# A change to a kernel

A Trainium2 kernel in raw Bass. Each change is traced through the code before it is run; then its result is given, and at the end why.

## The inputs

From the reference program:

~~~python
kernel_name = 'mk_adj_resnorm_d4_adj_r2_64a9f6'
~~~

The reference program's inputs, by name, type and shape:

~~~text
x: float32 [64, 128, 128]
adj: int32 [64, 128, 128]
nodemask: float32 [64, 128]
L0_gnn_W_fwd: float32 [128, 128]
L0_gnn_W_bwd: float32 [128, 128]
L0_gnn_W_loop: float32 [128, 128]
L0_gnn_Wg_fwd: float32 [128, 128]
L0_gnn_Wg_bwd: float32 [128, 128]
L0_gnn_Wg_loop: float32 [128, 128]
L0_gnn_b_fwd: float32 [39, 128]
L0_gnn_b_bwd: float32 [39, 128]
L0_gnn_b_loop: float32 [1, 128]
L0_gnn_bg_fwd: float32 [39, 128]
L0_gnn_bg_bwd: float32 [39, 128]
L0_gnn_bg_loop: float32 [1, 128]
L1_gnn_W: float32 [128, 128]
L1_gnn_a_1: float32 [128, 1]
L1_gnn_a_2: float32 [128, 1]
L1_gnn_a_12: float32 [128, 128]
L1_gnn_W_1: float32 [128, 128]
L1_gnn_W_2: float32 [128, 128]
L2_gnn_Wq: float32 [128, 128]
L2_gnn_bq: float32 [128]
L2_gnn_Wk: float32 [128, 128]
L2_gnn_bk: float32 [128]
L2_gnn_Wv: float32 [128, 128]
L2_gnn_bv: float32 [128]
L2_gnn_Wo: float32 [128, 128]
L2_gnn_bo: float32 [128]
L3_gnn_W: float32 [128, 128]
L3_gnn_a: float32 [32]
~~~

## The kernel

This version passes the check below. Parts that the changes do not touch are left out, as marked.

~~~python
from contextlib import ExitStack
import concourse.bass as bass
from concourse import mybir
F32 = mybir.dt.float32
BF16 = mybir.dt.bfloat16
I32 = mybir.dt.int32
ALU = mybir.AluOpType
ACT = mybir.ActivationFunctionType
AX = mybir.AxisListType
GRAPHS, N, D = 64, 128, 128
LAYERS = 4
G = 4
BATCHES = GRAPHS // G
W = G * D
HEADS = 8
HD = D // HEADS
HP = 32
HQ = 4
ALPHA = 0.2
EPS = 1e-5
MASKED = -1e30
REL_LAST = 40
RELS = REL_LAST - 1
def need(eng, sem, value):
    if not isinstance(value, int) or value > 0:
        eng.wait_ge(sem, value)
def need_or(eng, sem, value, before, count):
    if isinstance(value, int) and value <= 0:
        eng.wait_ge(before, count)
# ... lines 30 to 36 stand in the diff
    return not isinstance(b, int) or 0 <= b < BATCHES
def every_batch(eng, body, before=False, after=0):
    for b in range(-1 if before else 0, BATCHES + after):
        body(b, b % 2, b // 2)
def later_layers(eng, layer1, layer2, layer3):
    every_batch(eng, layer1, before=True, after=1)
    for t in range(-4, 0):
        layer2(t)
    layer1(BATCHES + 1, 1, BATCHES // 2)
    two_layers(layer2, layer3)
def two_layers(layer2, layer3):
    for t in range(GRAPHS):
        layer2(t)
    for t in range(-AHEAD, GRAPHS + BEHIND):
        layer2(GRAPHS + AHEAD + t)
        layer3(t)
def build(nc, t, out):
    ctx = ExitStack()
    with ctx:
        def sb(name, shape, dt=F32):
            return ctx.enter_context(nc.sbuf_tensor(name, shape, dt))
        sems = {}
        def sem(name):
# ... lines 60 to 66 stand in the diff
        identf = sb("identf", [128, 128])
        identb = sb("identb", [128, 128], BF16)
        headmask = sb("headmask", [128, HEADS])
        sel1 = sb("sel1", [128, HEADS * 128], BF16)
        sel2 = sb("sel2", [128, HEADS * 128], BF16)
        neghalf = sb("neghalf", [128, G])
# ... lines 73 to 82 left out
        ones = sb("ones", [128, 128], BF16)
        minus_one = sb("minus_one", [128, 1])
        a_cols = sb("a_cols", [128, 2])
        qk_bias = sb("qk_bias", [128, 4])
        evenodd = sb("evenodd", [128, 2])
        bk2 = sb("bk2", [128, 2])
# ... lines 89 to 91 left out
        bo3 = sb("bo3", [128, W], BF16)
        bo_row = sb("bo_row", [128, D])
        a3_row = sb("a3_row", [128, 2 * HD])
# ... lines 95 to 102 left out
        qT_w = sb("qT_w", [128, 128])
        kT_w = sb("kT_w", [128, 128])
        vT_w = sb("vT_w", [128, 128])
        oT_w = sb("oT_w", [128, 128])
# ... lines 107 to 109 left out
        X = sb("X", [128, GRAPHS * D])
        mask1 = sb("mask1", [128, GRAPHS * N], BF16)
        mask2 = sb("mask2", [128, GRAPHS * N], BF16)
# ... lines 113 to 118 left out
        xT = [sb(f"xT{s}", [128, W]) for s in range(2)]
        yb = [sb(f"yb{s}", [128, W]) for s in range(4)]
# ... lines 121 to 135 left out
        z1 = [sb(f"z1{s}", [128, W]) for s in range(2)]
# ... lines 137 to 139 left out
        qT = [uT[s] for s in range(2)]
        arena = sb("arena", [128, 16 * W])
        adj = arena[:].bitcast(I32)
        P2 = [arena[:, cols(i, 2 * W)] for i in range(3)]
        pT2 = [arena[:, cols(3 + i, 2 * W)] for i in range(2)]
        kk = [arena[:, cols(5 + i, 2 * W)] for i in range(2)]
        on = [arena[:, cols(14 + i, W)] for i in range(2)]
        onT = y2[0]
        t3 = kk
        vx = [sb(f"vx{s}", [128, G * HEADS * HP]) for s in range(2)]
        nmx2 = [sb(f"nmx2{i}", [128, HEADS]) for i in range(2)]
        rd3 = [sb(f"rd3{i}", [128, HEADS]) for i in range(2)]
        oT = [sb(f"oT{i}", [128, 2 * N]) for i in range(2)]
        eT = [sb(f"eT{s}", [128, W], BF16) for s in range(2)]
        ep = sb("ep", [128, G * 128], BF16)
        block = ctx.enter_context(nc.Block())
        def v3(ap, a):
            return ap.rearrange("p (a c) -> p a c", a=a)
        def x_of(b):
            return X[:, bass.ts(b, W)]
        def adj_of(b):
            return adj[:, bass.ts(b, W)]
        def heads_of(mask, b, g):
            return mask[:, bass.ts(G * b + g, N)].unsqueeze(1).broadcast_to([128, HQ, N])
# ... lines 164 to 170 stand in the diff
            return len(prep) - 1
        add(hg_w["loop"][:, 0:D], nat["L0_gnn_W_loop"])
        p = add(gT["loop"][:], nat["L0_gnn_Wg_loop"])
        add(hg_w["loop"][:, D:2 * D], nat["L0_gnn_W_loop"], gT["loop"][:], p)
        first = len(prep)
        w1_at = add(w1T[:], nat["L1_gnn_W"])
        a12_at = add(a12T[:], nat["L1_gnn_a_12"])
        gT_at = {k: add(gT[k][:], nat[f"L0_gnn_Wg_{k}"]) for k in ("fwd", "bwd")}
        for k in ("fwd", "bwd"):
            add(hg_w[k][:, 0:D], nat[f"L0_gnn_W_{k}"])
        a12w_at = add(a12w[:], a12T[:], w1T[:], a12_at)
        add(qT_w[:], nat["L2_gnn_Wq"])
        add(kT_w[:], nat["L2_gnn_Wk"])
        add(vT_w[:], nat["L2_gnn_Wv"])
        oT_at = add(oT_w[:], nat["L2_gnn_Wo"])
        add(bil[:], w1T[:], a12w[:], a12w_at)
        bvo_at = add(bvo[:], qk_bias[:, 3:4].broadcast_to([128, 128]), oT_w[:], oT_at)
        add(wa1[:], w1T[:], a_cols[:, 0:1].broadcast_to([128, 128]), w1_at)
        add(wa2[:], w1T[:], a_cols[:, 1:2].broadcast_to([128, 128]), w1_at)
        for k in ("fwd", "bwd"):
            add(hg_w[k][:, D:2 * D], nat[f"L0_gnn_W_{k}"], gT[k][:], gT_at[k])
        def prep_copies(eng, copy, steps):
            for i in steps:
                dst = prep[i][0]
                eng.wait_ge(sem("prep_mm"), i + 1)
                copy(dst, bank[4 + i % 4][:, 0:dst.shape[-1]]).then_inc(sem("prep"), 1)
# ... lines 197 to 207 left out
        ga = sb("ga", [128, N], I32)[:]
        gaf, gxT = yb[0][:, 0:N], xT[0][:, 0:D]
        onehot = pT1[0][:, 0:2 * N]
        ghg, gvals = hg[0][:, 0:4 * D], vals[0][:, 0:2 * D]
        gbias = lk[0][:, 0:4 * D]
        gsum = arena[:, 0:GRAPHS * D]
        rel = sb("rel", [128, 1])
        gmv, gbn, gln = mv[0][:, 0:2], bn[0][:, 0:6], ln[0][:, 0:3]
        STEPS = GRAPHS * (RELS + 1)
        def if_general(eng, body):
            eng.wait_ge(sem("flag_set"), 1)
            value = eng.value_load(flag[0:1, 0:1], min_val=0, max_val=1)
# ... lines 220 to 226 stand in the diff
                step(g, g, True, 0)
            with eng.Fori(0, RELS) as r:
                if bias:
                    bias(r)
                with eng.Fori(0, GRAPHS) as g:
                    step(GRAPHS * (r + 1) + g, g, False, r)
        def general_sync(sp):
            def body(sp):
                def bias(r):
                    sp.wait_ge(sem("G_hg"), GRAPHS * (r + 1))
                    for i, n in enumerate(("b_fwd", "bg_fwd", "b_bwd", "bg_bwd")):
                        src = t[f"L0_gnn_{n}"][bass.ds(r, 1), :].rearrange("a d -> (a d)").partition_broadcast(128)
                        sp.dma_start(gbias[:, cols(i)], src).then_inc(sem("G_bias"), 16)
                def load(i, g, loop, r):
                    need(sp, sem("G_sum"), i)
                    sp.dma_start(gx, t["x"][bass.ds(g, 1)].rearrange("g n d -> (g n) d")).then_inc(sem("G_x"), 16)
                    sp.dma_start(ga, t["adj"][bass.ds(g, 1)].rearrange("g n d -> (g n) d")).then_inc(sem("G_adj"), 16)
                general_steps(sp, load, bias)
                def again(g):
                    sp.wait_ge(sem("G_sum"), STEPS)
                    need(sp, sem("G_y"), g)
                    sp.dma_start(gx, t["x"][bass.ds(g, 1)].rearrange("g n d -> (g n) d")).then_inc(sem("G_x"), 16)
                    sp.wait_ge(sem("G_norm"), g + 1)
                    sp.dma_start(X[:, bass.ts(g, D)], xg[:]).then_inc(sem("G_kept"), 16)
                again(0)
# ... lines 252 to 257 stand in the diff
            nc.vector.tensor_reduce(toprow[:], bank[7][0:1, 0:128], AX.X, ALU.max).then_inc(sem("top_set"), 1)
            dve.wait_ge(sem("top_set"), 2)
            nc.vector.tensor_scalar(flag[:], toprow[:], 1.0, None, ALU.is_ge).then_inc(sem("flag_set"), 1)
        def general_dve(dve):
            def body(dve):
# ... lines 263 to 265 left out
                def bias(r):
                    dve.wait_ge(sem("G_onehot"), GRAPHS * (r + 1))
                    dve.wait_ge(sem("G_bias"), 64 * (r + 1))
                    nc.vector.tensor_scalar(rel[:], rel[:], 1.0, None, ALU.add).then_inc(sem("G_rel"), 1)
                def step(i, g, loop, r):
# ... lines 271 to 274 left out
                    if not loop:
                        dve.wait_ge(sem("G_rel"), r + 3)
                        nc.vector.tensor_scalar(onehot[:, 0:N], bank[1][:, 0:N], rel[:], None, ALU.is_equal)
                    nc.vector.tensor_scalar(onehot[:, N:2 * N], gaf, rel[:], None, ALU.is_equal).then_inc(sem("G_onehot"), 1)
                    dve.wait_ge(sem("G_hg_mm"), i + 1)
                    if loop:
                        nc.vector.tensor_tensor(ghg[:, 0:2 * D], bank[2][:, 0:2 * D], hg_bias[:], ALU.add).then_inc(sem("G_hg"), 1)
                    else:
                        nc.vector.tensor_tensor(ghg, bank[2], gbias, ALU.add).then_inc(sem("G_hg"), 1)
# ... lines 284 to 292 left out
                    else:
                        nc.vector.tensor_tensor(total, bank[3][:, 0:D], total, ALU.add).then_inc(sem("G_sum"), 1)
                general_steps(dve, step, bias)
                def norm(g):
# ... lines 297 to 307 left out
                    nc.vector.tensor_scalar(gln[:, 1:2], gmv[:, 1:2], EPS, None, ALU.add).then_inc(sem("G_stats"), 1)
# ... lines 309 to 312 left out
        def l3_weights(dve):
# ... lines 314 to 317 left out
            nc.vector.memset(bo3[:], 0.0).then_inc(sem("bo_set"), 1)
            dve.wait_ge(sem("kmask_set"), 1)
            nc.vector.tensor_scalar(bk2[:], evenodd[:], qk_bias[:, 1:2], None, ALU.mult).then_inc(sem("kmask_set"), 1)
            dve.wait_ge(sem("prep"), bvo_at + 1)
            nc.vector.tensor_tensor(bo2[:], bvo[:], bo_row[:], ALU.add).then_inc(sem("bo_set"), 1)
            for part in range(3):
                at = slice(32 * part, 32 * part + 1)
                dve.wait_ge(sem("bo_set"), 2 + 2 * part)
                nc.vector.tensor_copy(bo_part[:], bo2[:]).then_inc(sem("bo_set"), 1)
                dve.wait_ge(sem("bo_set"), 3 + 2 * part)
                nc.vector.tensor_copy(v3(bo3[at, :], G), bo_part[at, :].unsqueeze(1).broadcast_to([1, G, D]))
                nc.vector.tensor_tensor(bo2[:], bo2[:], bo_part[:], ALU.subtract).then_inc(sem("bo_set"), 1)
# ... lines 330 to 335 left out
            nc.vector.tensor_reduce(a3_sum[:], v3(a3_prod[:], 2 * HEADS), AX.X, ALU.add).then_inc(sem("dve_set"), 1)
# ... lines 337 to 347 left out
        def general_pe(pe):
            pe.wait_ge(sem("top_set"), 1)
            nc.tensor.transpose(bank[7][0:1, 0:128], topmost[:], identf[:]).then_inc(sem("top_mm"), 1)
            def body(pe):
                def step(i, g, loop, r):
                    mm = nc.tensor.matmul
# ... lines 354 to 358 left out
                    if loop:
                        mm(bank[2][:, 0:2 * D], gxT, hg_w["loop"][:], start=True, stop=True).then_inc(sem("G_hg_mm"), 1)
                    else:
                        mm(bank[2][:, 0:2 * D], gxT, hg_w["fwd"][:], start=True, stop=True)
                        mm(bank[2][:, 2 * D:4 * D], gxT, hg_w["bwd"][:], start=True, stop=True).then_inc(sem("G_hg_mm"), 1)
                    pe.wait_ge(sem("G_vals"), i + 1)
                    if loop:
                        mm(bank[3][:, 0:D], onehot[:, N:2 * N], gvals[:, 0:D], start=True, stop=True).then_inc(sem("G_z_mm"), 1)
                    else:
                        mm(bank[3][:, 0:D], onehot[:, 0:N], gvals[:, 0:D], start=True, stop=False)
                        mm(bank[3][:, 0:D], onehot[:, N:2 * N], gvals[:, D:2 * D], start=False, stop=True).then_inc(sem("G_z_mm"), 1)
                general_steps(pe, step)
            if_general(pe, body)
        def general_pool(pool):
            def body(pool):
                def norm(g):
                    need(pool, sem("G_kept"), 16 * g)
# ... lines 376 to 385 left out
        def _(sp):
# ... lines 387 to 392 left out
            for b in range(BATCHES):
                sp.wait_ge(sem("L3_norm_done"), b + 1)
                sp.dma_start(out[bass.ts(b, G)].rearrange("g n d -> n g d"), v3(x_of(b), G)).then_inc(sem("stored"), 16)
            sp.wait_ge(sem("stored"), 16 * BATCHES)
# ... lines 397 to 409 left out
        def y_slot_free(dve, L, b):
            if L == 3:
                if b < 2:
                    dve.wait_ge(sem("L2_norm_done"), BATCHES - 1 + b)
                need(dve, sem("L3_norm_done"), b - 3)
            elif b < 2:
                if L > 0:
                    dve.wait_ge(sem(f"L{L - 1}_norm_done"), BATCHES - 1 + b)
            else:
                dve.wait_ge(sem(f"L{L}_norm_done"), b - 1)
        def stats_nodes(dve, L, b, s, graphs):
            dve.wait_ge(sem(f"L{L}_y_done"), b + 1)
            for g in graphs:
                nc.vector.bn_stats(bn[s][:, cols(g, 6)], y_of(L, b)[:, cols(g)])
        def stats_done(dve, L, s):
            dve.drain()
            for g in range(G):
                nc.vector.bn_aggr(mv[s][:, cols(g, 2)], bn[s][:, cols(g, 6)])
            dve.drain()
            m = v3(mv[s][:], G)
            nc.vector.tensor_scalar(ln[s][:, 0:G], m[:, :, 0], -1.0, None, ALU.mult)
            nc.vector.tensor_scalar(ln[s][:, G:2 * G], m[:, :, 1], EPS, None, ALU.add)\
              .then_inc(sem(f"L{L}_stats_done"), 1)
# ... lines 433 to 436 left out
        def _(pool):
# ... lines 438 to 464 left out
            def layer2(t):
                if graph(t):
                    pool.wait_ge(sem("L2_max"), t + 1)
                    nc.gpsimd.tensor_tensor(v3(P2[t % 3], HEADS), v3(P2[t % 3], HEADS),
                                            nmx2[t % 2][:].unsqueeze(2).broadcast_to([128, HEADS, N]), ALU.add)\
                      .then_inc(sem("L2_less_max"), 1)
# ... lines 471 to 476 left out
            def layer3(t):
# ... lines 478 to 484 left out
                if j == 0 and real(b - 2):
                    pool.wait_ge(sem("L3_on"), G * (b - 1))
                    y = y_of(3, b - 2)
                    nc.gpsimd.tensor_tensor(y[:], y[:], x_of(b - 2), ALU.add).then_inc(sem("L3_y_done"), 1)
# ... lines 489 to 496 left out
        def _(act):
# ... lines 498 to 512 left out
            def layer0(b, s, turn):
                if real(b + 1):
                    act.wait_ge(sem("L0_xT_mm"), b + 2)
                    need(act, sem("L0_hg_mm"), b)
                    nc.scalar.copy(xT[1 - s][:], bank[0]).then_inc(sem("L0_xT"), 1)
                if real(b):
                    act.wait_ge(sem(f"adj_loaded{b}"), 16)
                    need(act, sem("L0_top"), b - 1)
                    nc.scalar.activation(elu[s][:], adj_of(b), ACT.Relu, bias=minus_one[:],
                                         accum_out=top[:, bass.ds(b, 1)]).then_inc(sem("L0_top"), 1)
# ... lines 523 to 534 left out
            nc.scalar.mul(qk_bias[:, 2:3], qk_bias[:, 0:1], HD ** -0.5).then_inc(sem("bq_scaled"), 1)
            prep_copies(act, nc.scalar.copy, range(first, len(prep)))
            general_act(act)
            def layer1(b, s, turn):
                if real(b - 2):
                    act.wait_ge(sem("L1_z"), b - 1)
# ... lines 541 to 544 left out
                if real(b):
                    act.wait_ge(sem("L1_u_mm"), b + 1)
                    need(act, sem("L1_logits_mm"), b - 1)
                    nc.scalar.activation(uT[s], bank[1], ACT.Identity, bias=wa1[:, 0:1]).then_inc(sem("L1_uT"), 1)
                if real(b - 1):
                    act.wait_ge(sem("L1_max"), b)
                    need(act, sem("L1_pT_mm"), b - 2)
                    for g in range(G):
                        last = nc.scalar.activation(e1[1 - s][:, cols(g)], lk[1 - s][:, cols(g)], ACT.Exp,
                                                    bias=nm1[1 - s][:, g:g + 1], accum_out=den1[1 - s][:, g:g + 1])
                    last.then_inc(sem("L1_exp"), 1)
                if real(b - 1):
                    act.wait_ge(sem("L1_pT_mm"), b)
                    need(act, sem("L1_z_mm"), b - 2)
                    nc.scalar.copy(pT1[1 - s], bank[4]).then_inc(sem("L1_pT"), 1)
                if real(b):
                    act.wait_ge(sem("L1_xw_mm"), b + 1)
                    need(act, sem("L1_z_mm"), b - 1)
                    need(act, sem("L1_z"), b - 1)
                    for half, dst in ((1, y2), (0, xw1)):
                        for i in range(2):
                            last = nc.scalar.copy(v3(dst[s][:, cols(i, 2 * D)], 2),
                                                  v3(bank[3 + 2 * i], 2)[:, :, cols(half)])
                    last.then_inc(sem("L1_xw"), 1)
                if real(b):
                    act.wait_ge(sem("L1_logits_mm"), b + 1)
# ... lines 571 to 614 stand in the diff
                        act.wait_ge(sem("L3_xT_mm"), b + 1)
                        need(act, sem("L3_v_mm"), b - 1)
                        nc.scalar.copy(xT[b % 2][:], early(t - 1)).then_inc(sem("L3_xT"), 1)
                    if k == 2:
                        act.wait_ge(sem("L3_eT_mm"), b + 1)
                        need(act, sem("L3_s_mm"), G * (b - 1))
                        nc.scalar.copy(eT[b % 2][:], early(t - 1).bitcast(BF16)[:, 0:W]).then_inc(sem("L3_eT"), 1)
# ... lines 622 to 628 stand in the diff
                    nc.scalar.copy(oT[g % 2][:], bank[7][:, 0:2 * N]).then_inc(sem("L3_oT"), 1)
                if k == 3 and real(b):
                    act.wait_ge(sem("L3_v_mm"), b + 1)
                    need(act, sem("L3_pv_mm"), G * (b - 1))
                    nc.scalar.copy(vx[b % 2][:].rearrange("p (a c) -> p a c", c=HP)[:, :, 0:HD],
                                   v3(early(t - 1), G * HEADS)).then_inc(sem("L3_v"), 1)
                if graph(t - 2):
                    act.wait_ge(sem("L3_less_max"), t - 1)
                    p = P2[(t - 2) % 3]
# ... lines 638 to 640 left out
        def _(dve):
            for s in range(2):
                nc.vector.memset(vx[s][:], 0.0)
            nc.vector.memset(bias3[:], 0.0).then_inc(sem("dve_set"), 1)
            dve.wait_ge(sem("dve_set"), 1)
            for s in range(2):
                nc.vector.memset(vx[s][:].rearrange("p (a c) -> p a c", c=HP)[:, :, HD:HD + 1], 1.0)
            prep_copies(dve, nc.vector.tensor_copy, range(first))
            dve.wait_ge(sem("L0_params"), 64)
            rest = hg_bias
            for part in range(3):
                row = slice(32 * part, 32 * part + 1)
# ... lines 653 to 657 left out
                dve.wait_ge(sem("bias_split"), 2 * part + 2)
                rest = bias_rest
            def layer0(b, s, turn):
                if real(b):
                    dve.wait_ge(sem(f"adj_loaded{b}"), 16)
# ... lines 663 to 669 stand in the diff
                                                       v3(hg[s][:, cols(i, 2 * D)], 2), ALU.mult)
                    last.then_inc(sem("L0_vals"), 1)
                if real(b - 1):
                    dve.wait_ge(sem("L0_z_mm"), b)
                    y_slot_free(dve, 0, b - 1)
                    nc.vector.scalar_tensor_tensor(yb[1 - s][:], bank[3], 0.0, x_of(b - 1), ALU.max, ALU.add)\
# ... lines 676 to 678 left out
            dve.wait_ge(sem("L0_top"), BATCHES)
            nc.vector.tensor_reduce(topmost[:], top[:], AX.X, ALU.max).then_inc(sem("top_set"), 1)
# ... lines 681 to 683 left out
            def layer1(b, s, turn):
                if real(b - 2):
                    dve.wait_ge(sem("L1_elu_exp"), b - 1)
                    nc.vector.scalar_tensor_tensor(elu[s][:], z1[s][:], 0.0, elu[s][:], ALU.max, ALU.add)\
                      .then_inc(sem("L1_elu"), 1)
                if real(b - 2):
                    y_slot_free(dve, 1, b - 2)
                    dve.wait_ge(sem("L1_elu"), b - 1)
                    nc.vector.scalar_tensor_tensor(yb[s][:], elu[s][:], -1.0, x_of(b - 2), ALU.add, ALU.add)\
                      .then_inc(sem("L1_y_done"), 1)
                    stats_dve(dve, 1, b - 2, s)
                if real(b + 1):
                    dve.wait_ge(sem("L1_xT_mm"), b + 2)
                    need(dve, sem("L1_logits_mm"), b)
                    nc.vector.tensor_copy(xT[1 - s][:], bank[0]).then_inc(sem("L1_xT"), 1)
# ... lines 699 to 701 left out
                if real(b - 1):
                    dve.wait_ge(sem("L1_rden"), b)
                    dve.wait_ge(sem("L1_z_mm"), b)
                    for g in range(G):
                        last = nc.vector.scalar_tensor_tensor(z1[1 - s][:, cols(g)], bank[6][:, cols(g)], rd1[1 - s][:, g:g + 1],
                                                              xw1[1 - s][:, cols(g)], ALU.mult, ALU.add)
                    last.then_inc(sem("L1_z"), 1)
                if real(b):
                    dve.wait_ge(sem("L1_scaled"), b + 1)
                    need(dve, sem("L1_exp"), b - 1)
# ... lines 712 to 761 stand in the diff
                if graph(g):
                    if g % G == 0:
                        y_slot_free(dve, 3, g // G)
                    dve.wait_ge(sem("L3_out_mm"), g + 1)
                    nc.vector.reciprocal(rd3[g % 2][:], o[:, :, HD]).then_inc(sem("L3_rden"), 1)
                    dve.wait_ge(sem("L3_rden"), g + 1)
                    nc.vector.tensor_tensor(v3(y_of(3, g // G)[:, cols(g % G)], HEADS), o[:, :, 0:HD],
                                            rd3[g % 2][:].unsqueeze(2).broadcast_to([128, HEADS, HD]), ALU.mult)\
                      .then_inc(sem("L3_on"), 1)
                b, k = (t + AHEAD - 1) // G, (t + AHEAD - 1) % G
                if k == 1 and real(b):
                    e = v3(early(t - 1)[:, 0:G * 2 * HEADS], G)
                    dve.wait_ge(sem("L3_e_mm"), b + 1)
                    need(dve, sem("L3_eT_mm"), b)
                    for part in range(3):
                        at = v3(ep[:], G)[:, :, 32 * part:32 * part + 2 * HEADS]
                        need(dve, sem("L3_split"), 5 * b + 2 * part)
                        nc.vector.tensor_copy(at, e).then_inc(sem("L3_split"), 1)
                        if part < 2:
                            dve.wait_ge(sem("L3_split"), 5 * b + 2 * part + 1)
                            nc.vector.tensor_tensor(e, e, at, ALU.subtract).then_inc(sem("L3_split"), 1)
                b, j = t // G, t % G
                if graph(t - 1):
# ... lines 785 to 791 stand in the diff
                    dve.wait_ge(sem("L3_leaky"), t)
                    need(dve, sem("L3_less_max"), t - 2)
                    nc.vector.tensor_reduce(nmx2[(t - 1) % 2][:], v3(p, HEADS), AX.X, ALU.max, negate=True)\
                      .then_inc(sem("L3_max"), 1)
                if j in (1, 2) and real(b - 2):
                    stats_nodes(dve, 3, b - 2, b % 2, (2 * j - 2, 2 * j - 1))
            later_layers(dve, layer1, layer2, layer3)
        @block.tensor
        def _(pe):
            mm = nc.tensor.matmul
            pe.wait_ge(sem("ident"), 1)
            pe.wait_ge(sem("L0_params"), 64)
            prep_pe(pe, range(first))
            def transposes(dst, src, n):
                for i in range(n):
                    last = nc.tensor.transpose(dst[:, cols(i)], src[:, cols(i)], identf[:])
                return last
            def layer0(b, s, turn):
                if real(b):
# ... lines 811 to 814 left out
                    for i in range(2):
                        mm(bank[1 + 3 * s + i], ones[:], bias3[:], start=True, stop=False)
                        for g in range(2):
                            last = mm(bank[1 + 3 * s + i][:, cols(g, 2 * D)], xT[s][:, cols(2 * i + g)], hg_w["loop"][:],
                                      start=False, stop=g == 1)
                    last.then_inc(sem("L0_hg_mm"), 1)
                if real(b + 1):
                    pe.wait_ge(sem(f"x_loaded{b + 1}"), 16)
                    need(pe, sem("L0_xT"), b + 1)
                    transposes(bank[0], x_of(b + 1), G).then_inc(sem("L0_xT_mm"), 1)
# ... lines 825 to 835 left out
            def layer1(b, s, turn):
                if real(b):
                    pe.wait_ge(sem("L1_xT"), b + 1)
                    need(pe, sem("L1_uT"), b)
                    mm(bank[1], bil[:], xT[s][:], start=True, stop=True).then_inc(sem("L1_u_mm"), 1)
                if real(b):
                    need_or(pe, sem("L1_xw"), b, sem("L0_y_done"), BATCHES)
                    for g in range(G):
                        last = mm(bank[3 + 2 * (g // 2)][:, cols(g % 2, 2 * D)], xT[s][:, cols(g)], w12[:], start=True, stop=True)
                    last.then_inc(sem("L1_xw_mm"), 1)
                if real(b):
                    need(pe, sem("L1_leaky"), b)
                    mm(bank[2], identb[:], mask1[:, bass.ts(b, W)], start=True, stop=False)
                    for g in range(G):
                        mm(bank[2][:, cols(g)], xT[s][:, cols(g)], wa2[:], start=False, stop=False)
                if real(b + 1):
                    pe.wait_ge(sem("L0_norm_done"), b + 2)
                    need(pe, sem("L1_xT"), b + 1)
                    transposes(bank[0], x_of(b + 1), G).then_inc(sem("L1_xT_mm"), 1)
                if real(b - 1):
                    pe.wait_ge(sem("L1_exp"), b)
                    need(pe, sem("L1_pT"), b - 1)
                    transposes(bank[4], e1[1 - s], G).then_inc(sem("L1_pT_mm"), 1)
                if real(b):
                    pe.wait_ge(sem("L1_uT"), b + 1)
                    for g in range(G):
                        last = mm(bank[2][:, cols(g)], uT[s][:, cols(g)], xT[s][:, cols(g)], start=False, stop=g == G - 1)
                    last.then_inc(sem("L1_logits_mm"), 1)
                if real(b - 1):
                    pe.wait_ge(sem("L1_pT"), b)
                    need(pe, sem("L1_z"), b - 1)
# ... lines 867 to 949 stand in the diff
                        mm(o, eT[b % 2][:, cols(j)], sel1[:, cols(i, HQ * 128)], start=False, stop=False)
                        for h in range(HQ):
                            last = mm(o[:, cols(h)], sel2[:, cols(HQ * i + h)], eT[b % 2][:, cols(j)],
                                      start=False, stop=h == HQ - 1)
                    last.then_inc(sem("L3_s_mm"), 1)
                g = t - 4
                if graph(g):
                    pe.wait_ge(sem("L3_pT"), g + 1)
                    need(pe, sem("L3_on"), g)
                    if g % G == 0:
                        pe.wait_ge(sem("L3_v"), g // G + 1)
                    for h in range(HEADS):
                        last = mm(bank[7][HP * (h % 4):HP * (h % 4) + HP, cols(h // 4)],
                                  vx[g // G % 2][:, cols(HEADS * (g % G) + h, HP)], pT2[g % 2][:, cols(h)],
                                  start=True, stop=True)
                    last.then_inc(sem("L3_pv_mm"), 1)
                if graph(t - 3):
                    pe.wait_ge(sem("L3_exp"), t - 2)
                    need_or(pe, sem("L3_pT"), t - 3, sem("L2_y_done"), BATCHES)
                    for i in range(2):
                        last = transposes(bank[4 + i], P2[(t - 3) % 3][:, cols(i, W)], HQ)
                    last.then_inc(sem("L3_pT_mm"), 1)
                b, k = (t + AHEAD) // G, (t + AHEAD) % G
                if real(b):
# ... lines 974 to 983 stand in the diff
                    if k == 2:
                        pe.wait_ge(sem("L3_split"), 5 * (b + 1))
                        for i in range(G):
                            last = nc.tensor.transpose(o.bitcast(BF16)[:, cols(i)], ep[:, cols(i)], identb[:])
                        last.then_inc(sem("L3_eT_mm"), 1)
                    if k == 3:
                        pe.wait_ge(sem("L3_eT"), b + 1)
                        for i in range(G):
                            last = mm(o[:, cols(i)], xT[b % 2][:, cols(i)], wh_w[:, 0:D], start=True, stop=True)
                        last.then_inc(sem("L3_v_mm"), 1)
                if graph(g):
                    pe.wait_ge(sem("L3_oT"), g + 1)
                    transposes(bank[7][:, 2 * N:4 * N], oT[g % 2], 2).then_inc(sem("L3_out_mm"), 1)
            later_layers(pe, layer1, layer2, layer3)
def kernel(**inputs):
# ... lines 999 to 1007 left out
    out = nc.dram_tensor("out", (GRAPHS, N, D), F32, kind="ExternalOutput").ap()
# ... lines 1009 to 1011 left out
~~~

## The check

Each version is built for the chip and then run in the instruction-level simulator with its race detector on. The run must end, and the outputs must be finite and agree with the reference within bounds. A version can fail by a data race, a semaphore race, a deadlock, NaN or inf, wrong values, a read of memory that it has not written, or a refusal by the build. The simulator fills memory that was never written with NaN and refuses most reads of bytes that still belong to an earlier tile.

## Change 1, to the kernel above

~~~diff
--- before.py
+++ after.py
@@ -30,7 +30,6 @@
     else:
         eng.wait_ge(sem, value)
 AHEAD, BEHIND = 5, 13
-HEAD_AT = (0, 1, 4, 5, 2, 3, 6, 7)
 def graph(t):
     return 0 <= t < GRAPHS
 def real(b):
@@ -60,7 +59,9 @@
             if name not in sems:
                 sems[name] = ctx.enter_context(nc.semaphore(name))
             return sems[name]
-        pair = [ctx.enter_context(nc.psum_tensor(f"pair{i}", [128, 1024], F32)) for i in range(4)]
+        quad = ctx.enter_context(nc.psum_tensor("quad", [128, 2048], F32))
+        pair = [quad[:, i * 1024:i * 1024 + 1024] for i in range(2)]
+        pair += [ctx.enter_context(nc.psum_tensor(f"pair{i}", [128, 1024], F32))[:] for i in range(2, 4)]
         bank = [pair[i // 2][:, i % 2 * 512:i % 2 * 512 + 512] for i in range(8)]
         def cols(i, n=D):
             return slice(i * n, i * n + n)
@@ -164,7 +165,11 @@
         def y_of(L, b):
             return yb[b % 4 if L == 3 else b % 2]
         def early(t):
-            return bank[5] if t < 0 else bank[6]
+            return bank[3] if t < 0 else bank[6]
+        def proj(t):
+            return bank[0] if t < 0 else bank[6]
+        def out_bank(b):
+            return bank[6] if b < BATCHES - 2 else bank[4]
         prep = []
         def add(dst, lhsT, rhs=None, after=-1):
             prep.append((dst, lhsT, rhs, after))
@@ -220,7 +225,7 @@
             with eng.If(value > 0):
                 eng.wait_ge(sem("L0_norm_done"), BATCHES)
                 body(eng)
-                eng.wait_ge(sem("G_kept"), 16 * GRAPHS)
+                eng.wait_ge(sem("G_again"), 16 * BATCHES)
         def general_steps(eng, step, bias=None):
             step(0, 0, True, 0)
             with eng.Fori(1, GRAPHS) as g:
@@ -252,6 +257,8 @@
                 with sp.Fori(1, GRAPHS) as g:
                     again(g)
                 sp.wait_ge(sem("G_kept"), 16 * GRAPHS)
+                for b in range(BATCHES):
+                    sp.dma_start(v3(adj_of(b), G), t["adj"][bass.ts(b, G)].rearrange("g n m -> n g m")).then_inc(sem("G_again"), 16)
             if_general(sp, body)
         def find_flag(dve):
             dve.wait_ge(sem("top_mm"), 1)
@@ -571,44 +578,50 @@
                     need(act, sem("L1_leaky"), b - 1)
                     nc.scalar.mul(small_t[s][:], bank[2], ALPHA).then_inc(sem("L1_scaled"), 1)
             def layer2(t):
-                b, j = (t - 1) // G, (t - 1) % G
-                if j == 0 and real(b + 1):
+                b, j = t // G, t % G
+                if j == 1 and real(b + 1):
                     act.wait_ge(sem("L2_xT_mm"), b + 2)
                     need(act, sem("L2_v_mm"), b)
-                    nc.scalar.copy(xT[(b + 1) % 2][:], bank[4]).then_inc(sem("L2_xT"), 1)
-                if j == 1 and real(b + 1):
+                    nc.scalar.copy(xT[(b + 1) % 2][:], proj(t - 1)).then_inc(sem("L2_xT"), 1)
+                if j == 1 and real(b):
+                    act.wait_ge(sem("L2_v_mm"), b + 1)
+                    need(act, sem("L2_pv_mm"), G * (b - 1))
+                    nc.scalar.copy(vx[b % 2][:].rearrange("p (a c) -> p a c", c=HP)[:, :, 0:HD],
+                                   v3(bank[7], G * HEADS)).then_inc(sem("L2_v"), 1)
+                if j == 2 and real(b + 1):
                     act.wait_ge(sem("L2_k_mm"), b + 2)
-                    need(act, sem("L2_s_mm"), 2 * G * b)
+                    need(act, sem("L2_s_mm"), G * b)
                     if b == -1:
                         act.wait_ge(sem("kmask_set"), 2)
+                        act.wait_ge(sem("mask2_made"), BATCHES)
                     k = kk[(b + 1) % 2].rearrange("p (g e n) -> p e g n", g=G, e=2)
                     for e in range(2):
-                        last = nc.scalar.activation(k[:, e], v3(bank[5], G), ACT.Identity, bias=bk2[:, e:e + 1],
+                        last = nc.scalar.activation(k[:, e], v3(bank[7], G), ACT.Identity, bias=bk2[:, e:e + 1],
                                                     scale=evenodd[:, e:e + 1])
                     last.then_inc(sem("L2_k"), 1)
-                if j == 2 and real(b + 1):
+                if j == 3 and real(b + 1):
                     act.wait_ge(sem("L2_q_mm"), b + 2)
-                    need(act, sem("L2_s_mm"), 2 * G * b)
-                    nc.scalar.activation(qT[(b + 1) % 2], bank[5], ACT.Identity, bias=qk_bias[:, 2:3],
+                    need(act, sem("L2_s_mm"), G * b)
+                    nc.scalar.activation(qT[(b + 1) % 2], bank[7], ACT.Identity, bias=qk_bias[:, 2:3],
                                          scale=HD ** -0.5).then_inc(sem("L2_q"), 1)
-                if graph(t - 2):
-                    act.wait_ge(sem("L2_pT_mm"), t - 1)
-                    need(act, sem("L2_pv_mm"), t - 3)
-                    nc.scalar.copy(pT2[t % 2], pair[1][:]).then_inc(sem("L2_pT"), 1)
+                if graph(t - 3):
+                    act.wait_ge(sem("L2_pv_mm"), t - 2)
+                    need(act, sem("L2_out_mm"), t - 4)
+                    nc.scalar.copy(oT[(t - 3) % 2][:], bank[6][:, 0:2 * N]).then_inc(sem("L2_oT"), 1)
                 if graph(t - 1):
                     act.wait_ge(sem("L2_less_max"), t)
                     p = P2[(t - 1) % 3]
                     nc.scalar.activation(p, p, ACT.Exp).then_inc(sem("L2_exp"), 1)
-                if graph(t - 3):
-                    act.wait_ge(sem("L2_pv_mm"), t - 2)
-                    need(act, sem("L2_out_mm"), t - 4)
-                    nc.scalar.copy(oT[(t - 3) % 2][:], bank[6][:, 0:2 * N]).then_inc(sem("L2_oT"), 1)
+                if graph(t - 2):
+                    act.wait_ge(sem("L2_pT_mm"), t - 1)
+                    need(act, sem("L2_pv_mm"), t - 3)
+                    nc.scalar.copy(pT2[t % 2], pair[2]).then_inc(sem("L2_pT"), 1)
             def layer3(t):
                 g = t - 4
                 if graph(g):
                     act.wait_ge(sem("L3_pT_mm"), g + 1)
                     need(act, sem("L3_pv_mm"), g - 1)
-                    nc.scalar.copy(pT2[g % 2], pair[2][:]).then_inc(sem("L3_pT"), 1)
+                    nc.scalar.copy(pT2[g % 2], pair[2]).then_inc(sem("L3_pT"), 1)
                 b, k = (t + AHEAD - 1) // G, (t + AHEAD - 1) % G
                 if real(b):
                     if k == 0:
@@ -622,7 +635,7 @@
                 if graph(t):
                     act.wait_ge(sem("L3_s_mm"), t + 1)
                     need(act, sem("L3_leaky"), t - 1)
-                    nc.scalar.mul(t3[t % 2], pair[t % 2][:], ALPHA).then_inc(sem("L3_scaled"), 1)
+                    nc.scalar.mul(t3[t % 2], pair[t % 2], ALPHA).then_inc(sem("L3_scaled"), 1)
                 if graph(g):
                     act.wait_ge(sem("L3_pv_mm"), g + 1)
                     need(act, sem("L3_out_mm"), g - 1)
@@ -663,7 +676,6 @@
                     need(dve, sem("L0_z_mm"), b - 1)
                     nc.vector.tensor_scalar(loopm[s][:], adj_of(b), 1.0, None, ALU.is_equal)
                     nc.vector.tensor_scalar(mask1[:, bass.ts(b, W)], adj_of(b), 0.0, MASKED, ALU.is_le, ALU.mult)
-                    nc.vector.tensor_scalar(mask2[:, bass.ts(b, W)], adj_of(b), 0.0, MASKED, ALU.is_equal, ALU.mult)
                     dve.wait_ge(sem("L0_gate"), b + 1)
                     for i in range(2):
                         last = nc.vector.tensor_tensor(v3(vals[s][:, cols(i, 2 * D)], 2), v3(bank[1 + 3 * s + i], 4)[:, 0:4:2, :],
@@ -712,50 +724,46 @@
                     nc.vector.tensor_tensor(lk[s], bank[2], small_t[s][:], ALU.max).then_inc(sem("L1_leaky"), 1)
                     dve.wait_ge(sem("L1_leaky"), b + 1)
                     nc.vector.tensor_reduce(nm1[s][:], v3(lk[s], G), AX.X, ALU.max, negate=True).then_inc(sem("L1_max"), 1)
+                    nc.vector.tensor_scalar(mask2[:, bass.ts(b, W)], adj_of(b), 0.0, MASKED, ALU.is_equal, ALU.mult)\
+                      .then_inc(sem("mask2_made"), 1)
             def layer2(t):
-                b, j = (t - 1) // G, (t - 1) % G
-                g = t - 5
-                o = bank[7][:, 0:2 * N].rearrange("p (h c) -> p h c", h=HEADS)
+                b, j = t // G, t % G
+                if graph(t):
+                    p = P2[t % 3].rearrange("p (s e n) -> p s e n", s=4, e=2)
+                    s = quad[:].rearrange("p (s e n) -> p s e n", s=4, e=4)[:, :, 0:2]
+                    dve.wait_ge(sem("L2_s_mm"), t + 1)
+                    need(dve, sem("L2_pT_mm"), t - 2)
+                    nc.vector.tensor_tensor(p, s, mask2[:, cols(t)].unsqueeze(1).unsqueeze(1).broadcast_to([128, 4, 2, N]), ALU.add)\
+                      .then_inc(sem("L2_masked"), 1)
+                if j == 2 and real(b - 3):
+                    stats_done(dve, 2, (b - 3) % 2)
+                if graph(t):
+                    dve.wait_ge(sem("L2_masked"), t + 1)
+                    need(dve, sem("L2_less_max"), t - 1)
+                    nc.vector.tensor_reduce(nmx2[t % 2][:], v3(P2[t % 3], HEADS), AX.X, ALU.max, negate=True)\
+                      .then_inc(sem("L2_max"), 1)
+                g = t - 4
                 if graph(g):
+                    o = bank[7][:, 0:2 * N].rearrange("p (h c) -> p h c", h=HEADS)
                     dve.wait_ge(sem("L2_out_mm"), g + 1)
                     nc.vector.reciprocal(rd3[g % 2][:], o[:, :, HD]).then_inc(sem("L2_rden"), 1)
-                if j == 0 and real(b):
-                    dve.wait_ge(sem("L2_v_mm"), b + 1)
-                    need(dve, sem("L2_pv_mm"), G * (b - 1))
-                    nc.vector.tensor_copy(vx[b % 2][:].rearrange("p (a c) -> p a c", c=HP)[:, :, 0:HD],
-                                          v3(bank[5], G * HEADS)).then_inc(sem("L2_v"), 1)
-                if j == 1 and real(b - 2):
-                    dve.wait_ge(sem("L2_onT_mm"), b - 1)
-                    need(dve, sem("L2_o_mm"), b - 2)
-                    nc.vector.tensor_copy(onT, bank[4]).then_inc(sem("L2_onT"), 1)
-                if j == 3 and real(b - 2):
-                    dve.wait_ge(sem("L2_o_mm"), b - 1)
-                    y_slot_free(dve, 2, b - 2)
-                    nc.vector.tensor_tensor(yb[b % 2][:], bank[4], x_of(b - 2), ALU.add).then_inc(sem("L2_y_done"), 1)
-                if graph(g):
                     if g % G == 0:
                         need(dve, sem("L2_onT_mm"), g // G - 1)
                     dve.wait_ge(sem("L2_rden"), g + 1)
                     nc.vector.tensor_tensor(v3(on[g // G % 2][:, cols(g % G)], HEADS), o[:, :, 0:HD],
                                             rd3[g % 2][:].unsqueeze(2).broadcast_to([128, HEADS, HD]), ALU.mult)\
                       .then_inc(sem("L2_on"), 1)
-                if graph(t):
-                    dve.wait_ge(sem("L2_s_mm"), 2 * (t + 1))
-                    need(dve, sem("L2_pT_mm"), t - 2)
-                    nc.vector.tensor_tensor(v3(P2[t % 3], HEADS), v3(pair[0][:], HEADS),
-                                            mask2[:, cols(t)].unsqueeze(1).broadcast_to([128, HEADS, N]), ALU.add)\
-                      .then_inc(sem("L2_masked"), 1)
-                if t % G == 2 and real(t // G - 3):
-                    stats_done(dve, 2, (t // G - 3) % 2)
-                if graph(t):
-                    dve.wait_ge(sem("L2_masked"), t + 1)
-                    need(dve, sem("L2_less_max"), t - 1)
-                    nc.vector.tensor_reduce(nmx2[t % 2][:], v3(P2[t % 3], HEADS), AX.X, ALU.max, negate=True)\
-                      .then_inc(sem("L2_max"), 1)
-                b = t // G - 3
-                if real(b):
-                    if t % G < 2:
-                        stats_nodes(dve, 2, b, b % 2, (2 * (t % G), 2 * (t % G) + 1))
+                if j < 2 and real(b - 3):
+                    stats_nodes(dve, 2, b - 3, (b - 3) % 2, (2 * j, 2 * j + 1))
+                last = b - 2 == BATCHES - 1
+                if j == (0 if last else 2) and real(b - 2):
+                    dve.wait_ge(sem("L2_onT_mm"), b - 1)
+                    need(dve, sem("L2_o_mm"), b - 2)
+                    nc.vector.tensor_copy(onT, out_bank(b - 2)).then_inc(sem("L2_onT"), 1)
+                if j == (1 if last else 3) and real(b - 2):
+                    dve.wait_ge(sem("L2_o_mm"), b - 1)
+                    y_slot_free(dve, 2, b - 2)
+                    nc.vector.tensor_tensor(yb[b % 2][:], out_bank(b - 2), x_of(b - 2), ALU.add).then_inc(sem("L2_y_done"), 1)
             def layer3(t):
                 g = t - 5
                 o = bank[7][:, 2 * N:4 * N].rearrange("p (h c) -> p h c", h=HEADS)
@@ -785,7 +793,7 @@
                     p = P2[(t - 1) % 3]
                     dve.wait_ge(sem("L3_scaled"), t)
                     need(dve, sem("L3_pT_mm"), t - 3)
-                    nc.vector.tensor_tensor(p, pair[(t - 1) % 2][:], t3[(t - 1) % 2], ALU.max).then_inc(sem("L3_leaky"), 1)
+                    nc.vector.tensor_tensor(p, pair[(t - 1) % 2], t3[(t - 1) % 2], ALU.max).then_inc(sem("L3_leaky"), 1)
                 if j == 3 and real(b - 2):
                     stats_done(dve, 3, b % 2)
                 if graph(t - 1):
@@ -867,83 +875,108 @@
                     for g in range(G):
                         last = mm(bank[6][:, cols(g)], pT1[1 - s][:, cols(g)], y2[1 - s][:, cols(g)], start=True, stop=True)
                     last.then_inc(sem("L1_z_mm"), 1)
+            def back(b):
+                if b < BATCHES - 2:
+                    need(pe, sem("L2_oT"), G * (b + 2))
+                else:
+                    pe.wait_ge(sem("L2_pT"), GRAPHS)
+                    need(pe, sem("L2_y_done"), b)
+                pe.wait_ge(sem("L2_on"), G * (b + 1))
+                transposes(out_bank(b), on[b % 2], G).then_inc(sem("L2_onT_mm"), 1)
+            def project_out(b):
+                pe.wait_ge(sem("L2_onT"), b + 1)
+                if b == 0:
+                    pe.wait_ge(sem("bo_set"), 8)
+                mm(out_bank(b), ones[:], bo3[:], start=True, stop=False)
+                for g in range(G):
+                    last = mm(out_bank(b)[:, cols(g)], onT[:, cols(g)], oT_w[:], start=False, stop=g == G - 1)
+                last.then_inc(sem("L2_o_mm"), 1)
             def layer2(t):
                 b, j = t // G, t % G
                 s = b % 2
-                def strips(first):
-                    for i in range(first, first + 2):
-                        rows = slice(HP * i, HP * i + HP)
-                        last = mm(bank[i % 2][:, cols(i // 2, 2 * N)], qT[s][rows, cols(j)], kk[s][rows, cols(j, 2 * N)],
-                                  start=True, stop=True)
-                        last.then_inc(sem("L2_s01_mm" if first == 0 else "L2_s_mm"), 1)
                 if graph(t):
                     if j == 0:
                         pe.wait_ge(sem("L2_k"), b + 1)
                         pe.wait_ge(sem("L2_q"), b + 1)
                     need(pe, sem("L2_masked"), t)
-                    strips(0)
-                if graph(t - 2):
-                    pe.wait_ge(sem("L2_exp"), t - 1)
-                    need_or(pe, sem("L2_pT"), t - 2, sem("L1_xw"), BATCHES)
-                    for i in range(2):
-                        last = transposes(bank[2 + i], P2[(t - 2) % 3][:, cols(i, W)], HQ)
-                    last.then_inc(sem("L2_pT_mm"), 1)
-                if graph(t):
-                    pe.wait_ge(sem("L2_s01_mm"), 2 * (t + 1))
-                    strips(2)
+                    for i in range(4):
+                        rows = slice(HP * i, HP * i + HP)
+                        last = mm(bank[i][:, 0:2 * N], qT[s][rows, cols(j)], kk[s][rows, cols(j, 2 * N)], start=True, stop=True)
+                    last.then_inc(sem("L2_s_mm"), 1)
+                if j == 1 and real(b):
+                    need(pe, sem("L2_on"), t - 4)
+                    for g in range(G):
+                        last = mm(bank[7][:, cols(g)], xT[s][:, cols(g)], vT_w[:], start=True, stop=True)
+                    last.then_inc(sem("L2_v_mm"), 1)
+                if j == 2 and real(b + 1):
+                    pe.wait_ge(sem("L2_xT"), b + 2)
+                    need(pe, sem("L2_v"), b + 1)
+                    need(pe, sem("L2_on"), t - 4)
+                    mm(bank[7], kT_w[:], xT[1 - s][:], start=True, stop=True).then_inc(sem("L2_k_mm"), 1)
+                if j == 3 and real(b - 2) and b - 2 < BATCHES - 2:
+                    back(b - 2)
+                if j == 3 and real(b + 1):
+                    pe.wait_ge(sem("L2_k"), b + 2)
+                    need(pe, sem("L2_on"), t - 4)
+                    mm(bank[7], qT_w[:], xT[1 - s][:], start=True, stop=True).then_inc(sem("L2_q_mm"), 1)
                 g = t - 3
                 if graph(g):
                     pe.wait_ge(sem("L2_pT"), g + 1)
-                    need_or(pe, sem("L2_oT"), g, sem("L1_z"), BATCHES)
-                    if g % G == 0:
+                    need(pe, sem("L2_oT"), g)
+                    if j == 0:
+                        need(pe, sem("L2_y_done"), b - 2)
+                    if j == 1 and real(b + 1):
+                        pe.wait_ge(sem("L2_xT"), b + 2)
+                    if j == 3:
+                        need(pe, sem("L2_onT"), b - 1)
+                    if j == 3:
                         pe.wait_ge(sem("L2_v"), g // G + 1)
                     for h in range(HEADS):
                         last = mm(bank[6][HP * (h % 4):HP * (h % 4) + HP, cols(h // 4)],
-                                  vx[g // G % 2][:, cols(HEADS * (g % G) + h, HP)],
-                                  pT2[g % 2][:, cols(HEAD_AT.index(h))], start=True, stop=True)
+                                  vx[g // G % 2][:, cols(HEADS * (g % G) + h, HP)], pT2[g % 2][:, cols(h)],
+                                  start=True, stop=True)
                     last.then_inc(sem("L2_pv_mm"), 1)
+                if graph(t - 2):
+                    pe.wait_ge(sem("L2_exp"), t - 1)
+                    need(pe, sem("L2_pT"), t - 2)
+                    for i in range(2):
+                        last = transposes(bank[4 + i], P2[(t - 2) % 3][:, cols(i, W)], HQ)
+                    last.then_inc(sem("L2_pT_mm"), 1)
                 g = t - 4
                 if graph(g):
                     pe.wait_ge(sem("L2_oT"), g + 1)
                     need(pe, sem("L2_on"), g)
+                    if j == 1 and real(b):
+                        pe.wait_ge(sem("L2_v"), b + 1)
+                    if j == 2 and real(b + 1):
+                        pe.wait_ge(sem("L2_k"), b + 2)
+                    if j == 3 and real(b + 1):
+                        pe.wait_ge(sem("L2_q"), b + 2)
                     transposes(bank[7], oT[g % 2], 2).then_inc(sem("L2_out_mm"), 1)
                 if j == 0 and real(b + 1):
                     pe.wait_ge(sem("L1_norm_done"), b + 2)
-                    need_or(pe, sem("L2_y_done"), b - 2, sem("L1_pT"), BATCHES)
-                    need(pe, sem("L2_xT"), b + 1)
-                    transposes(bank[4], x_of(b + 1), G).then_inc(sem("L2_xT_mm"), 1)
-                if j == 0 and real(b):
-                    pe.wait_ge(sem("L2_q"), b + 1)
-                    for g in range(G):
-                        last = mm(bank[5][:, cols(g)], xT[s][:, cols(g)], vT_w[:], start=True, stop=True)
-                    last.then_inc(sem("L2_v_mm"), 1)
-                if j == 1 and real(b + 1):
-                    pe.wait_ge(sem("L2_xT"), b + 2)
-                    need_or(pe, sem("L2_v"), b + 1, sem("L1_xw"), BATCHES)
-                    mm(bank[5], kT_w[:], xT[1 - s][:], start=True, stop=True).then_inc(sem("L2_k_mm"), 1)
-                if j == 1 and real(b - 2):
-                    pe.wait_ge(sem("L2_on"), G * (b - 1))
-                    pe.wait_ge(sem("L2_xT"), min(b + 2, BATCHES))
-                    if b >= BATCHES:
-                        need(pe, sem("L2_y_done"), b - 2)
-                    transposes(bank[4], on[s], G).then_inc(sem("L2_onT_mm"), 1)
-                if j == 2 and real(b + 1):
-                    pe.wait_ge(sem("L2_k"), b + 2)
-                    mm(bank[5], qT_w[:], xT[1 - s][:], start=True, stop=True).then_inc(sem("L2_q_mm"), 1)
-                if j == 3 and real(b - 2):
-                    pe.wait_ge(sem("L2_onT"), b - 1)
-                    if b == 2:
-                        pe.wait_ge(sem("bo_set"), 8)
-                    mm(bank[4], ones[:], bo3[:], start=True, stop=False)
-                    for g in range(G):
-                        last = mm(bank[4][:, cols(g)], onT[:, cols(g)], oT_w[:], start=False, stop=g == G - 1)
-                    last.then_inc(sem("L2_o_mm"), 1)
+                    if b == 0:
+                        pe.wait_ge(sem("L1_z"), BATCHES)
+                    need(pe, sem("L2_oT"), t - 2)
+                    need(pe, sem("L2_y_done"), b - 2)
+                    transposes(proj(t), x_of(b + 1), G).then_inc(sem("L2_xT_mm"), 1)
+                if t == GRAPHS + 2:
+                    back(BATCHES - 2)
+                if j == 3 and real(b - 2) and b - 2 < BATCHES - 1:
+                    need(pe, sem("L2_oT"), min(t - 2, GRAPHS))
+                    project_out(b - 2)
+                if t == GRAPHS + 4:
+                    back(BATCHES - 1)
+                if t == GRAPHS + 5:
+                    project_out(BATCHES - 1)
             def layer3(t):
                 b, j = t // G, t % G
                 if graph(t):
                     if j == 0:
                         pe.wait_ge(sem("L3_eT"), b + 1)
                     need(pe, sem("L3_leaky"), t - 1)
+                    if t == 1:
+                        pe.wait_ge(sem("L3_xT"), 2)
                     for i in range(2):
                         o = bank[2 * (t % 2) + i]
                         mm(o, identb[:], heads_of(mask2, b, j), start=True, stop=False)
@@ -974,10 +1007,12 @@
                     o = early(t)
                     if k == 0:
                         pe.wait_ge(sem("L2_norm_done"), b + 1)
-                        need_or(pe, sem("L3_v"), b, sem("L2_v"), BATCHES)
+                        need_or(pe, sem("L3_v"), b, sem("L2_masked"), GRAPHS)
                         transposes(o, x_of(b), G).then_inc(sem("L3_xT_mm"), 1)
                     if k == 1:
                         pe.wait_ge(sem("L3_xT"), b + 1)
+                        if t == 0:
+                            pe.wait_ge(sem("L2_y_done"), BATCHES - 1)
                         for i in range(G):
                             last = mm(o[:, cols(i, 2 * HEADS)], xT[b % 2][:, cols(i)], wh_w[:, D:], start=True, stop=True)
                         last.then_inc(sem("L3_e_mm"), 1)
~~~

### Trace

1. The hunks in order.
- `HEAD_AT` goes; `pT2` is read by `cols(h)`.
- Banks 0-3 become one tensor `quad`; PSUM stays at 8 banks.
- `early(t<0)` moves from bank 5 to 3; `proj` (bank 0, then 6) and `out_bank` (6, bank 4 for b=14, 15) are new.
- The general branch reloads `adj` and ends on `G_again`.
- ACT layer2: v copy taken over; k, q, v from bank 7; pT from `pair[2]`; new wait on `mask2_made`.
- DVE: `mask2` moves from layer0 to layer1; layer2 is reordered.
- PE layer2: scores in banks 0-3, one `L2_s_mm` increment per graph; `back`, `project_out`; layer3 gets two new waits and `L2_masked` in place of `L2_v`.

2. Head layout. Strip i writes `bank[i][:, 0:2*N]`, two heads each. `quad` as `(s e n)` with e=4, sliced `0:2`, takes those 256 columns per bank into `P2` in order 2i+e. The old order put strips 0,2,1,3 side by side, which is `HEAD_AT`; natural order now matches `cols(h)`. Four row tiles write four banks, so no two of them access one bank at the same time, which the Trainium skill's "PSUM — Partial Sum Buffer" rules out for different row tiles. The DVE add has one PSUM input and three free dims. `L2_s_mm` waits were rescaled to `t + 1` and `G * b`.

3. Is `adj` alive when `mask2` is made? `adj` aliases `arena`. ACT's first `kk` write waits `mask2_made >= 16`. `later_layers` runs DVE layer1(15) before layer2(-4), and it needs only L1 work, of which ACT's part is issued earlier, so no cycle forms. DVE's `P2` write waits `L2_s_mm`, which follows `L2_k`, which follows `mask2_made`; this also orders the read of `mask2`. The DVE write of `on` is later in the same chain. In the general branch `gsum` overwrites `adj`; the reload follows `G_kept`, and every engine waits `G_again >= 256`, the full count of 16 DMAs.

4. `bo_set >= 8`: memset 1, add 1, three parts of 2 make 8.

5. Layer 1 to layer 2 handover, t=-4..2.
- t=-4, `proj` = bank 0: last read by the DVE copy that gives `L1_xT` 16, which PE awaited at layer1(15).
- t=-2, k into bank 7: unused in layer 1; the flag read precedes `flag_set`, awaited in `if_general`.
- t=0, strips into banks 0-3 wait `L2_k >= 1`, `L2_q >= 1`. ACT's reads of banks 1, 2, 3 in layer1(15) are earlier on ACT. DVE's bank 2 read (`L1_leaky` 16) leads to `L1_exp` 16, awaited by PE at layer1(16). The ACT read of bank 0 precedes `L2_k_mm`.
- t=0, `proj` = bank 6 waits `L1_z >= 16`.
- t=2, banks 4, 5: PE awaited `L1_pT >= 16` at layer1(16); `L1_xw` 16 is earlier on ACT.
The removed `need_or` waits are all covered.

6. Bank 7 in steady state. `out_mm` of graph g is issued at t=g+4; DVE reads it at its step g+4, giving `L2_on` = g+1. At step t the previous `out_mm` is graph t-5, so `L2_on >= t-4` is exact for v, k and q. k waits `L2_v >= b+1`, q waits `L2_k >= b+2`. `out_mm` waits v, k or q by j; at j=0 PE has awaited `L2_q >= b+1` at the strips. For t=0..3 without `out_mm`: v(0) at t=1 follows `L2_q >= 1`; v(1) at t=5 needs `L2_on >= 1`. Tail: t=61 waits `L2_v >= 16`; t=62, 63 have no k, q.

7. Bank 6 in steady state. j=0: pv waits `L2_oT >= t-3` and `L2_y_done >= b-2`, the count after y(b-3) at DVE step 4b-1. xT waits `L2_oT >= t-2`. j=1: pv waits `L2_xT >= b+2`. j=2: pv of graph 4b-1. j=3: `back(b-2)` waits `L2_oT >= 4b`, the copy of graph 4b-1, made at ACT step 4b+2. Correct so far. Then pv waits `L2_onT >= b-1`.

8. Can that wait be met? With B=b-2, `back(B)` stands at PE step 4B+11 (`if j == 3 and real(b - 2)`), after the strips of graph 4B+11. The DVE copy stands under `if j == (0 if last else 2) and real(b - 2)`, at DVE step 4B+10, and waits `L2_onT_mm >= b-1`.
B=0: DVE at t=10 waits `L2_onT_mm >= 1`. PE gives it in `back(0)` at t=11. To arrive there PE needs:
- strips at t=11: `L2_masked >= 11`, from DVE step 10, issued before the onT wait;
- `L2_oT >= 8`: ACT step 10, after `L2_pv_mm >= 8` from PE step 10;
- `L2_on >= 4`: DVE step 7.
PE step 10 needs `L2_on >= 6` (DVE step 9), `L2_exp >= 9`, `L2_pT >= 8`, `L2_k >= 4`; ACT step 10 supplies k after `L2_k_mm`. None needs DVE step 11, so `back(0)` runs and DVE's step 10 ends.

9. PE step 11 further. q waits `L2_on >= 7`: graph 6, DVE step 10, before the onT copy; it needs `out_mm` of graph 6 from PE step 10. pv(8) waits `L2_pT >= 9`, ACT step 10's last item, after `L2_exp` 10, which needs Pool and `L2_max` 10 from DVE step 9. `out_mm`(7) waits `L2_q >= 4` at ACT step 11. `project_out(0)` waits `L2_oT >= 9`, ACT step 11, after pv(8). DVE step 11 takes s(11), `out_mm`(7), then `L2_o_mm >= 1`. `y_slot_free` wants earlier norms. PE step 12 needs `L2_masked >= 12` and `L2_y_done >= 1`, both DVE step 11. No cycle appears.

10. Tail, t=64..69. B=13 runs normally at t=63; pv(61) at t=64 waits `L2_y_done >= 14`. t=66: `back(14)` into bank 4 waits `L2_pT >= 64` (ACT step 65), `y_done >= 14`, `L2_on >= 60`; DVE copies at step 66. t=67: `project_out(14)`, y at DVE 67. t=68: `back(15)` waits `y_done >= 15`, `L2_on >= 64` (DVE 67); copy at DVE 68; t=69 `project_out(15)`, y at 69.

11. Interleave with layer 3: layer2(64+5+t) runs with layer3(t), so layer3(-5) follows step 64.
- t=-5: xT into bank 3 waits `L2_masked >= 64`; t=-1 is k=0 of b=1, again bank 3, after `L3_v >= 1`.
- t=0: `early` = bank 6; `L2_oT` 64 was awaited at step 67. Scores go to banks 0, 1.
- t=1: scores into banks 2, 3 wait `L3_xT >= 2`, the last read of bank 3.
- t=3: transposes into banks 4, 5 wait `L2_y_done >= 16`.
- t=4: bank 7 follows `L2_on >= 64`.
- `xT[0]` rewritten by L3 b=0: last read by v(14); `xT[1]` by v(15), earlier on PE than `L3_xT_mm`. `vx[0]` likewise follows pv(59).
- `L2_norm_done >= 1, 2` are long met. Pool's norm lines and part of DVE's L3 are left out.

12. `vx` copy on ACT: waits `L2_pv_mm >= 4(b-1)`, the last pv of batch b-2. `onT` reuse waits `L2_o_mm >= b-2`; its alias `y2[0]` was read by `L1_z_mm` long before. `on` reuse at DVE step 4b+4 needs `L2_onT_mm >= b-1`, given at PE step 4b+3 and already awaited.

13. Weighing. No unordered bank access or wait cycle shows in the printed lines. The riskiest new access is bank 6, shared at j=3 by onT transposes, pv and the output projection; `need(pe, sem("L2_onT"), b - 1)` and `need(pe, sem("L2_oT"), min(t - 2, GRAPHS))` close it. The forecast is a pass, with a residual race risk in the unseen Pool lines.

Verdict before the run: it passes the check (chance of passing: 77 in 100).

### Result

The version passed the check. It also gave the right result on a Trainium2 chip.

## Why change 1 passed

A near version failed with a data race:

~~~text
PsumBankConflict: PSUM bank conflict (core 0): Activation READ(pair3) and the earlier PE WRITE(pair3) both use PSUM bank 7, partitions 0-31, and nothing orders them: the earlier instruction is PE instruction #688 and engine Activation is only synchronized with PE instructions through #683.
Prior Instruction I-7511 :  PE Matmult wait:S[L2_xT]>=2 out=[dt.float32@pair3_set+512:[[1024, 128], [1, 512]]] in=[dt.float32@xT1_set:[[512, 128], [1, 512]], dt.float32@kT_w_set:[[128, 128], [1, 128]]] start_tensor_calc=True stop_tensor_calc=True tile_size=(128, 128) tile_position=(0, 0)  update:S[L2_k_mm]++1
[cut]
~~~

From that version to this one:

~~~diff
--- before.py
+++ after.py
@@ -170,5 +170,5 @@
             return bank[0] if t < 0 else bank[6]
         def out_bank(b):
-            return bank[6] if b < BATCHES - 1 else bank[4]
+            return bank[6] if b < BATCHES - 2 else bank[4]
         prep = []
         def add(dst, lhsT, rhs=None, after=-1):
@@ -877,5 +877,9 @@
                     last.then_inc(sem("L1_z_mm"), 1)
             def back(b):
-                need(pe, sem("L2_oT"), min(G * (b + 2), GRAPHS))
+                if b < BATCHES - 2:
+                    need(pe, sem("L2_oT"), G * (b + 2))
+                else:
+                    pe.wait_ge(sem("L2_pT"), GRAPHS)
+                    need(pe, sem("L2_y_done"), b)
                 pe.wait_ge(sem("L2_on"), G * (b + 1))
                 transposes(out_bank(b), on[b % 2], G).then_inc(sem("L2_onT_mm"), 1)
@@ -907,7 +911,8 @@
                 if j == 2 and real(b + 1):
                     pe.wait_ge(sem("L2_xT"), b + 2)
+                    need(pe, sem("L2_v"), b + 1)
                     need(pe, sem("L2_on"), t - 4)
                     mm(bank[7], kT_w[:], xT[1 - s][:], start=True, stop=True).then_inc(sem("L2_k_mm"), 1)
-                if j == 3 and real(b - 2) and b - 2 < BATCHES - 1:
+                if j == 3 and real(b - 2) and b - 2 < BATCHES - 2:
                     back(b - 2)
                 if j == 3 and real(b + 1):
@@ -925,4 +930,5 @@
                     if j == 3:
                         need(pe, sem("L2_onT"), b - 1)
+                    if j == 3:
                         pe.wait_ge(sem("L2_v"), g // G + 1)
                     for h in range(HEADS):
@@ -955,4 +961,6 @@
                     need(pe, sem("L2_y_done"), b - 2)
                     transposes(proj(t), x_of(b + 1), G).then_inc(sem("L2_xT_mm"), 1)
+                if t == GRAPHS + 2:
+                    back(BATCHES - 2)
                 if j == 3 and real(b - 2) and b - 2 < BATCHES - 1:
                     need(pe, sem("L2_oT"), min(t - 2, GRAPHS))
~~~

The change moves layer 2's v, k and q projections into bank 7, which also takes the `L2_out_mm` transposes. Each PE write there must wait for the previous reader. The Trainium skill's "PSUM — Partial Sum Buffer" gives the rule: two engines on one bank and quadrant at once raise a collision and readers can get wrong data.

The weak place is t=2. PE writes k of batch 1 over v of batch 0, which ACT copies into `vx` after `L2_v_mm >= 1`. From batch 1 on, the transposes at j=1 already wait `L2_v >= b + 1`. At t=1 they are skipped, since g=-3, and `need(pe, sem("L2_on"), t - 4)` emits nothing for -2. `L2_xT >= 2` does not help either: ACT issues that copy before the v copy. The line that closes the gap is `need(pe, sem("L2_v"), b + 1)` before the k matmul.

The near version lacked it. Its message names I-7511, `wait:S[L2_xT]>=2`, `update:S[L2_k_mm]`, which is the k matmul at t=2. The ACT read is cut from the message, but only the v copy fits. PE awaited the k and q copies of batch 0 at t=0, and ACT's next read of bank 7 waits `L2_k_mm >= 2`. The count agrees: #683 as the last v matmul, four score matmuls, then #688.

The trace in hindsight. Step 6 decided it with "k waits `L2_v >= b+1`", the line the near version lacked. It did not see that this wait is the sole guard at t=2, and its walk of t=0..3 skipped that write. Step 13 ranked bank 6 as riskiest, while the near version's race was on bank 7; no run without the bank 6 waits is shown.

Step 5's "unused in layer 1", step 9's "`y_slot_free` wants earlier norms" and step 11's norm counts rested partly on left-out lines. The race detector's pass settles the doubt about the Pool lines for the simulator; the chip run gave the right result.

To carry over. When a software-pipelined kernel moves several producers into one PSUM bank, list for each PE write the wait on the previous reader, and run the first steps by hand, where `graph(g)` skips whole blocks and `need` with a count of zero or less emits no wait.
